# A change to a kernel

A Trainium2 kernel in raw Bass. Each change is traced through the code before it is run; then its result is given, and at the end why.

## The inputs

From the reference program:

~~~python
kernel_name = 'mk_conv_preact_d2_conv_nhwc512_r4_dd1042'
_drawn_inputs = setup_inputs
def setup_inputs(seed: int=0):
    np.random.seed(seed)
    _w = jnp.asarray
    def _rec_inputs():
        import jax
        import jax.numpy as jnp
        _gk = jax.random.key(seed)
        x = -0.0002091 + 1 * jax.random.normal(jax.random.fold_in(_gk, 1), (16, 28, 28, 128), jnp.float32)
        return x
    x = _rec_inputs()
    def _L0_conv_setup():
        import jax, jax.numpy as jnp
        import numpy as np
        from jax import lax
        NUM_GROUPS = 32
        key = jax.random.key(seed)
        kx, kw = jax.random.split(key)
        B, H, Wd, Cin = (16, 28, 28, 128)
        filters = 128
        x = jax.random.normal(kx, (B, H, Wd, Cin), dtype=jnp.float32)
        W = jax.random.normal(kw, (3, 3, Cin // NUM_GROUPS, filters), dtype=jnp.float32) * 0.05
        return {'x': x, 'W': W}
    _L0_conv_all = _L0_conv_setup()
    _L0_conv_in = {k: v for k, v in _L0_conv_all.items() if k in ('W',)}
    del _L0_conv_all
    def _L1_conv_setup():
        import jax, jax.numpy as jnp
        import numpy as np
        DIM = 128
        HEADS = 16
        HEAD_DIM = DIM // HEADS
        K = 7
        R = (K - 1) // 2
        SCALE = HEAD_DIM ** (-0.5)
        key = jax.random.key(seed)
        k0, k1, k2, k3 = jax.random.split(key, 4)
        x = jax.random.normal(k0, (8, 56, 56, DIM), jnp.float32)
        w_qkv = jax.random.normal(k1, (DIM, 3 * DIM), jnp.float32) * 0.02
        b_qkv = jnp.zeros((3 * DIM,), jnp.float32)
        rpb = jax.random.normal(k2, (HEADS, 2 * K - 1, 2 * K - 1), jnp.float32) * 0.02
        w_proj = jax.random.normal(k3, (DIM, DIM), jnp.float32) * 0.02
        b_proj = jnp.zeros((DIM,), jnp.float32)
        return {'x': x, 'w_qkv': w_qkv, 'b_qkv': b_qkv, 'rpb': rpb, 'w_proj': w_proj, 'b_proj': b_proj}
    _L1_conv_all = _L1_conv_setup()
    _L1_conv_in = {k: v for k, v in _L1_conv_all.items() if k in ('w_qkv', 'b_qkv', 'rpb', 'w_proj', 'b_proj')}
    del _L1_conv_all
    return {'x': x, 'L0_conv_W': _L0_conv_in['W'], 'L1_conv_w_qkv': _L1_conv_in['w_qkv'], 'L1_conv_b_qkv': _L1_conv_in['b_qkv'], 'L1_conv_rpb': _L1_conv_in['rpb'], 'L1_conv_w_proj': _L1_conv_in['w_proj'], 'L1_conv_b_proj': _L1_conv_in['b_proj']}
def setup_inputs(seed=0):
    import zlib
    import numpy as np
    out = dict(_drawn_inputs(seed))
    spreads = {'L1_conv_b_qkv': (0.0, 0.416), 'L1_conv_b_proj': (0.0, 0.1)}
    factors = {'L1_conv_w_qkv': 8.0, 'L1_conv_rpb': 8.0, 'L1_conv_w_proj': 2.697}
    for name, (base, spread) in spreads.items():
        noise = np.random.default_rng([zlib.crc32(name.encode()), seed]).standard_normal(out[name].shape)
        drawn = base * np.exp(spread * noise) if base else spread * noise
        out[name] = jnp.asarray(drawn.astype(out[name].dtype))
    for name, factor in factors.items():
        out[name] = (out[name] * factor).astype(out[name].dtype)
    return out
~~~

## The kernel

This version passes the check below. Parts that the changes do not touch are left out, as marked.

~~~python
from contextlib import ExitStack
import concourse.bass as bass
from concourse import mybir
IMAGES, SIDE, CH = 16, 28, 128
POS = SIDE * SIDE
HEADS, HEAD_DIM = 16, 8
WIN, REACH = 7, 3
TABLE = 2 * WIN - 1
HALF = POS // 2
HALF_ROWS = SIDE // 2
NORM_GROUP = 4
PAD = SIDE + 2
PIECES, PIECE = 7, POS // 7
PATCH = 8
ROWS_OF_PATCHES = SIDE // 2
OUTER_PATCHES = 3 * ROWS_OF_PATCHES
MIDDLE_PATCHES = ROWS_OF_PATCHES // 2
PATCHES = OUTER_PATCHES + MIDDLE_PATCHES
CHUNK_Q = PATCH * PATCHES
TILES = 16
OUTER_W, MIDDLE_W, MIDDLE_COL = 16, 10, 9
OUTER_COL = (0, SIDE - OUTER_W)
STRIP = PAD * OUTER_W
MIDDLE_AT = 2 * STRIP
VALUES = MIDDLE_AT + 320
MIDDLE_FIRST, MIDDLE_ROWS = (0, 12), 19
CHUNK_KEYS = STRIP + 192
PAIRS = ((0, 0), (0, 1), (1, 0), (1, 1), (0, 2), (2, 0))
HEAD_ROWS = len(PAIRS) * HEAD_DIM
PEAK_ROW = 2 * HEAD_ROWS
HEAD_PAIRS = HEADS // 2
WINDOWS = 14
X_RING = 4
OUTER_KINDS = (0, 1, 2, 12, 13)
NEG = -1.0e30
CHUNK_BANKS = 9
PATCH_KEYS = 80
BIAS_PATCHES = 25
def outer_window(rt):
    return min(max(rt - 1, 0), 11)
def tile_of(a, n):
    if n < ROWS_OF_PATCHES:
        u = outer_window(n)
        return 3 * n, 3, 2 * u * OUTER_W, a * STRIP + 2 * u * OUTER_W, u
    first, count, row = middle_tile(a, n)
    return (first, count, STRIP + (row + 1 - MIDDLE_FIRST[a]) * MIDDLE_W, MIDDLE_AT + (row + 1) * MIDDLE_W, n - 2)
def middle_tile(a, n):
    return {(0, 14): (42, 4, 0), (0, 15): (46, 3, 5), (1, 14): (42, 3, 11), (1, 15): (45, 4, 17)}[a, n]
def bias_kinds(a):
    out, at = [], a * BIAS_COLS // 2
    for n in (*OUTER_KINDS, 14, 15):
        count = tile_of(a, n)[1]
        out.append((n, at, count))
        at += HEADS * PATCH * count
    return out
BIAS_COLS = 2 * HEADS * PATCH * (3 * len(OUTER_KINDS) + MIDDLE_PATCHES)
def bias_at(a, n):
    kind = n if n in (0, 1, 12, 13, 14, 15) else 2
    return next(at for m, at, _ in bias_kinds(a) if m == kind)
def kind_of_row(rt):
    return OUTER_KINDS.index(rt if rt in OUTER_KINDS else 2)
def patch_bank(a, b):
    if b < 7:
        return 6 * b, 6, (0 if b == 0 else 12 if b == 6 else 6)
    n = 14 + b - 7
    first, count, _ = middle_tile(a, n)
    return first, count, 18 + first - OUTER_PATCHES
def patch_keys(a, t):
    if t >= OUTER_PATCHES:
        rt = MIDDLE_PATCHES * a + t - OUTER_PATCHES
        return STRIP + (2 * outer_window(rt) - MIDDLE_FIRST[a]) * MIDDLE_W, 0, MIDDLE_W
    rt, j = divmod(t, 3)
    return 2 * outer_window(rt) * OUTER_W, PATCH_COL[a][j], OUTER_W
PATCH_COL = ((0, 1, 5), (1, 5, 6))
LEFT, WHOLE, RIGHT = (0, 0, 0), (0, 1, 1), (1, 2, 6)
PATCH_SOURCES = [(r, source) for r in range(len(OUTER_KINDS)) for source in (LEFT, WHOLE, RIGHT)]
def patch_source(a, i):
    if i >= 18:
        return kind_of_row(MIDDLE_PATCHES * a + i - 18), WHOLE
    r, j = divmod(i, 3)
    return (0, 1, 2, 2, 3, 4)[r], {(0, 0): LEFT, (1, 2): RIGHT}.get((a, j), WHOLE)
SEL_OUTER = TABLE * OUTER_W
SEL_MIDDLE_FIRST = -4
SEL_MIDDLE = 24 * MIDDLE_W
SEL_COLS = 24 * SEL_OUTER + 4 * SEL_MIDDLE
TABLE_SPLIT = 7
TABLE_PARTS = (TABLE_SPLIT * TABLE, (TABLE - TABLE_SPLIT) * TABLE)
def query_of(a, n, q, j):
    r, c = divmod(q, 4)
    if n < ROWS_OF_PATCHES:
        return 2 * n + r, 16 * a + 4 * j + c
    first = middle_tile(a, n)[0] - OUTER_PATCHES
    return 2 * (MIDDLE_PATCHES * a + first + j) + r, 12 + c
def selection_at(a, n, q, j):
    row, col = query_of(a, n, q, j)
    if n < ROWS_OF_PATCHES:
        first = 2 * outer_window(n) - 1
        return (12 * a + col - 16 * a) * SEL_OUTER + (first - row + WIN - 1) * OUTER_W
    first = middle_tile(a, n)[2]
    return 24 * SEL_OUTER + (col - 12) * SEL_MIDDLE + (first - row + WIN - 1 - SEL_MIDDLE_FIRST) * MIDDLE_W
C_ID, C_GROUP, C_HEAD, C_OUT, CONSTS = 0, 128, 256, 272, 276
# ... lines 102 to 112 left out
        for n, at, count in bias_kinds(a):
# ... lines 114 to 133 left out
                k = dw - (WIN - 1) + 12 + c4 - MIDDLE_COL
                if 0 <= k < MIDDLE_W:
                    sel[part, entry, 24 * SEL_OUTER + c4 * SEL_MIDDLE + (dh - SEL_MIDDLE_FIRST) * MIDDLE_W + k] = 1
    return c, window, (sel * BF16_ONE).astype(np.uint16)
def build(nc, x, conv_w, w_qkv, b_qkv, rpb, w_proj, b_proj, const, window, select, out):
    F32, BF16 = mybir.dt.float32, mybir.dt.bfloat16
    ALU, ACT, AX = mybir.AluOpType, mybir.ActivationFunctionType, mybir.AxisListType
    SCALE = float(HEAD_DIM) ** -0.5
    x_mid = nc.dram_tensor("x_mid", (IMAGES, CH, POS), F32, kind="Internal").ap()
    q_parts = nc.dram_tensor("q_parts", (2, 2, len(PAIRS), HEAD_DIM, HEAD_PAIRS, 2 * CHUNK_Q), BF16, kind="Internal").ap()
    k_parts = nc.dram_tensor("k_parts", (2, 2, len(PAIRS), HEAD_DIM, HEAD_PAIRS, 2 * CHUNK_KEYS), BF16, kind="Internal").ap()
    sums = nc.dram_tensor("sums", (2, 8, 2 * CHUNK_Q), F32, kind="Internal").ap()
    ctx = ExitStack()
    with ctx:
        def sb(name, shape, dt=F32):
            return ctx.enter_context(nc.sbuf_tensor(name, shape, dt))
        cst = sb("cst", [128, CONSTS])
        identb = sb("identb", [128, 128], BF16)
        wqkv = sb("wqkv", [128, 3 * CH])
        wqk = sb("wqk", [128, 2, CH])
# ... lines 154 to 161 left out
        S = sb("S", [128, 4, 512])
        VT = sb("VT", [128, 4, 4, 64])
        mcol = sb("mcol", [128, PATCHES], BF16)
        masked = sb("masked", [128, 2, 256])
        halves = sb("halves", [128, 2, 128])
        packed = sb("packed", [128, PATCHES])
# ... lines 168 to 175 left out
        area = [sb("area0", [128, IMAGES * POS]), sb("area1", [128, 13032])]
        def part(i, first, size, dt=F32):
            v = area[i][:, first:first + size]
            return v if dt == F32 else v.bitcast(dt)
        X = area[0][:, :].rearrange("p (i n) -> p i n", n=POS)
# ... lines 181 to 190 left out
        KP, QP = HEAD_PAIRS * CHUNK_KEYS // 2, HEAD_PAIRS * CHUNK_Q
        key_rows = [part(0, i * KP, KP, BF16).rearrange("p (g k) -> p g k", g=HEAD_PAIRS) for i in range(2)]
        query_rows = [part(0, 2 * KP + i * QP, QP, BF16).rearrange("p (g h q t) -> p g h q t", g=HEAD_PAIRS, h=2, q=PATCH)
                      for i in range(2)]
# ... lines 195 to 197 left out
        k1 = [part(1, 4480 + i * CHUNK_KEYS, CHUNK_KEYS, BF16) for i in range(2)]
        k23 = [part(1, 5824 + i * CHUNK_KEYS, CHUNK_KEYS, BF16) for i in range(2)]
        normed = part(1, 7520, 2 * CHUNK_Q)
        V = [part(1, 8512 + i * VALUES, VALUES) for i in range(2)]
        qf = part(1, 11072, POS)
        qparts = [part(1, 11856 + i * CHUNK_Q, CHUNK_Q, BF16) for i in range(3)]
        KINDS = [(a, n, at, count) for a in range(2) for n, at, count in bias_kinds(a)]
        def turned_bias(k):
            return PS[:, k % 8, 0:64].bitcast(BF16)
        PS = ctx.enter_context(nc.psum_tensor("PS", [128, 8, 512], F32))
        SCORE, SUM, VALUE, PEAK, MISC = 0, 2, 4, 5, 6
        ROWS_IN = 16 * 4
        CREDIT = {"xin_kept": X_RING, "conv_added": 4, "weighted": 4, "selected": 2, "half": 2,
                  "value_out": 1, "summed": 1, "normed": 1, "out_done": 1}
        EACH = {"misc_in": 20, "misc_out": 20, "rows_in": 4 * ROWS_IN, "middle_in": 64, "scores": 64, "biased": 64, "probs": 64,
                "weighted": 64, "selected": 64, "half": 64, "summed": 64, "qbd": 4, "qbd_too": 4, "peak_in": 4 * CHUNK_BANKS,
                "peak_out": 4 * CHUNK_BANKS, "value_in": 4 * WINDOWS, "value_out": 4 * WINDOWS,
                "lead": 6, "rest": 12, "second": 6, "third": 12, "k_stored": 192, "q_stored": 192,
                "sums_out": 128, "packed_in": 64, "recip": 4, "recip_out": 64, "den_in": 128, "normed": 4,
                "xa_in": 32, "xr_in": 32, "residual": 2, "out_done": 32, "xn_ready": 2}
        s = {name: ctx.enter_context(nc.semaphore("s_" + name)) for name in (
            *EACH, "init", "spaces", "weights", "scratch", "warm", "cleared", "x_mid_out", "pool_loaded", "const_in", "loaded",
            "xin_in0", "xin_in1", "xin_in2", "xin_in3", "xin_turned", "xin_kept", "table_in", "table_split",
            "table_picked", "table_kept", "rounded", "turned", "placed", "dve_chain", "mean_in", "mean_sum", "var_in",
            "var_sum", "sqrt_in", "sqrt_out", "padded_ready", "conv", "conv_added", "first_stats")}
        def wait(eng, name, k, j=None, each=None):
            k += CREDIT.get(name, 0)
            assert k >= 0 if j is None else k > 0, (name, k)
            eng.wait_ge(s[name], k if j is None else j * (each or EACH[name]) + k)
        ident, group = cst[:, C_ID:C_ID + 128], cst[:, C_GROUP:C_GROUP + 128]
        MEAN, RSTD = 0, 1
        INITS, SPACES, WEIGHTS = 10, 5, 3
        SMALL_LOADS, POOL_LOADS = 16 * 5, 16 * (4 + 9 + 2 + 1)
        MISC_IMAGE, MISC_FIRST = 10, 6
        block = ctx.enter_context(nc.Block())
        Q, KEY, VAL = range(3)
        PROJECTED = {0: (KEY, 0), 1: (KEY, 1), 3: (Q, 0), 5: (Q, 1), 26: (VAL, 0), 28: (VAL, 1)}
        MISC_PROJECT, MISC_TURN = 13, 24
        SPREAD = ({12: (0, 1), 13: (2,), 14: (3,), 15: (4,), 0: (8, 9, 10), 1: (11, 12, 13), 2: (14, 15)},
                  {12: (0,), 13: (1,), 14: (2,), 15: (3,), 0: (9, 10), 1: (12, 13), 2: (14, 15)})
        SPREAD_TOO = ({12: (5,), 13: (6, 7)}, {12: (4,), 13: (5,), 14: (6, 7), 0: (8,), 1: (11,)})
        def spread_for(split, a, late):
            return [h for n, heads in split[1 - a if late else a].items() for h in heads if (n < 12) == late]
        FIRST_BANK, RECIPROCAL, NORMALIZE, NEXT_IMAGE, RESIDUAL = 3, 6, 12, 30, 20
        K_PIECE, Q_PIECE = CHUNK_KEYS // 2, CHUNK_Q
        LEAD = {3: ("k", 0), 5: ("k", 1), 7: ("q", 0)}
        SECOND = {8: ("k", 0), 10: ("k", 1), 14: ("q", 0)}
        REST = {4: ("k", 0), 5: ("k", 1), 6: ("k", 2), 7: ("k", 3), 8: ("q", 0), 9: ("q", 1)}
        THIRD = {10: ("k", 0), 11: ("k", 1), 12: ("k", 2), 13: ("k", 3), 17: ("q", 0), 18: ("q", 1)}
        def misc_project(c):
            return MISC_FIRST + MISC_IMAGE * (c // 2) + (9 if c % 2 else 4 if c < 2 * IMAGES else 0)
        def misc_qkv(i, which, half):
            at = 2 * (KEY, Q, VAL).index(which) + half
            return MISC_IMAGE * (i - 1) + MISC_FIRST + at + (3 if which == VAL else 0) if i else at
        def misc_turn(i, part):
            return MISC_FIRST + MISC_IMAGE * i + (5 if i < IMAGES else 1) + part
        def new_window(n):
            w = tile_of(0, n)[4]
            return w if n == 0 or tile_of(0, n - 1)[4] != w else None
        def window_for_next(c, n):
            c, n = (c, n + 1) if n + 1 < TILES else (c + 1, 0)
            w = new_window(n)
            return None if w is None else (c, n, WINDOWS * c + w)
        def tiles_until(w):
            c, k = divmod(w, WINDOWS)
            return TILES * c + max(n for n in range(TILES) if tile_of(0, n)[4] == k) + 1
        @block.sync
        def _(sp):
# ... lines 266 to 269 left out
            for k in range(3):
                order = "(g l d o) -> l d g o" if k < 2 else "(l d g o) -> l d g o"
                sp.dma_start(bqkv[:, k:k + 1], b_qkv[CH * k:CH * (k + 1)].rearrange(order, l=2, d=HEAD_DIM, o=1),
                             allow_slow_non_contiguous=True).then_inc(s["loaded"], 16)
            sp.dma_start(bproj[:, :], b_proj.rearrange("(p o) -> p o", o=1)).then_inc(s["loaded"], 16)
            with nc.sync.Fori(0, IMAGES // X_RING - 1) as j:
                for b in range(X_RING):
                    wait(sp, "xin_turned", b + 1, j, X_RING)
                    sp.dma_start(xin[b], x[X_RING * j + X_RING + b].rearrange("(k p) c -> p k c", p=PIECE)
                                 ).then_inc(s[f"xin_in{b}"], 16)
            with nc.sync.Fori(0, IMAGES // 2) as j:
                for b in range(2):
                    wait(sp, "conv_added", 2 * b + 2, j, 4)
                    sp.dma_start(x_mid[2 * j + b], X[:, 2 * j + b, :]).then_inc(s["x_mid_out"], 16)
            def load_next(img):
                sp.dma_start(xa[:, :], x_mid[img]).then_inc(s["xa_in"], 16)
            def load_residual(img):
                sp.dma_start(xr[:, :], x_mid[img]).then_inc(s["xr_in"], 16)
            def store_parts(j, i, third):
                def store(parts, to, pair, slots, done):
                    for slot in slots:
                        sp.dma_start(to.rearrange("l s d g n -> s l (d g) n")[slot], parts[PAIRS[slot][pair]]
                                     ).then_inc(s[done], 16)
                keys = ((k1[i % 2], k23[0], k23[1]), k_parts[i % 2], 1)
                queries = (qparts, q_parts[i % 2], 0)
                slots = [[slot for slot, pair in enumerate(PAIRS) if (pair[which] == 2) == third] for which in range(2)]
                if third:
                    wait(sp, "third", 6 * i + 6, j)
                else:
                    wait(sp, "second", 3 * i + 2, j)
                store(*keys, slots[1], "k_stored")
                if not third:
                    wait(sp, "second", 3 * i + 3, j)
                store(*queries, slots[0], "q_stored")
            def fill_queries(j, c):
                if c % 2 == 0:
                    wait(sp, "q_stored", 96 * (c // 2 + 1), j)
                for l in range(2):
                    sp.dma_start(query_rows[c % 2][HEAD_ROWS * l:HEAD_ROWS * (l + 1), :, l, :, :].rearrange("r g q t -> r g (q t)"),
                                 q_parts[c // 2 % 2, l].rearrange("s d g (a n) -> a (s d) g n", a=2)[c % 2]
                                 ).then_inc(s["rows_in"], 16)
            def fill_keys(j, c):
                if c % 2 == 0:
                    wait(sp, "k_stored", 96 * (c // 2 + 1), j)
                sp.dma_start(key_rows[c % 2][0:PEAK_ROW],
                             k_parts[c // 2 % 2].rearrange("l s d g (a n) -> a (l s d) g n", a=2)[c % 2]
                             ).then_inc(s["rows_in"], 16)
            def move_maxima(j, c, middle):
                banks, patches = ((CHUNK_BANKS, slice(OUTER_PATCHES, PATCHES)) if middle
                                  else (CHUNK_BANKS - 2, slice(0, OUTER_PATCHES)))
                wait(sp, "peak_out", c * CHUNK_BANKS + banks, j)
                row = query_rows[c % 2][PEAK_ROW:PEAK_ROW + 1].rearrange("o g h q t -> o (g h q) t")
                sp.dma_start(row[:, :, patches], mcol[:, patches]).then_inc(s["middle_in" if middle else "rows_in"], 16)
            def collect_denominators(j, c):
                to = sums[(c + 1) % 2]
                wait(sp, "summed", TILES * c, j)
                for g in range(2):
                    sp.dma_start(to[4 * g:4 * g + 4, :],
                                 sel[64 * g + 32:64 * g + 64:HEAD_DIM, (c + 1) % 2, :, :, :].rearrange("p g q t -> p (g q t)")
                                 ).then_inc(s["sums_out"], 16)
                wait(sp, "sums_out", 32 * (c + 1), j)
                sp.dma_start(packed[:, :], to.rearrange("h n -> (h n)").rearrange("(p n) -> p n", p=128)
                             ).then_inc(s["packed_in"], 16)
            def spread_reciprocals(j, c):
                to = sums[(c + 1) % 2]
                wait(sp, "recip", c + 1, j)
                sp.dma_start(to.rearrange("h n -> (h n)").rearrange("(p n) -> p n", p=128), packed[:, :]
                             ).then_inc(s["recip_out"], 16)
                wait(sp, "recip_out", 16 * (c + 1), j)
                for g in range(2):
                    src = to[4 * g:4 * g + 4, :].unsqueeze(1).broadcast_to([4, HEAD_DIM, 2 * CHUNK_Q])
                    sp.dma_start(den[64 * g:64 * g + 32, :], src).then_inc(s["den_in"], 16)
            def store(j, i, img):
                wait(sp, "misc_out", misc_turn(i, 1) + 1, j)
                sp.dma_start(out[img].rearrange("(k p) c -> p k c", p=PIECE), ot[:, :, :]).then_inc(s["out_done"], 16)
            sp.wait_ge(s["x_mid_out"], 16 * IMAGES)
            load_next(0)
            sp.wait_ge(s["spaces"], SPACES)
            store_parts(None, 0, False)
            store_parts(None, 0, True)
            sp.wait_ge(s["xn_ready"], 1)
            load_next(1)
            fill_queries(None, 0)
            fill_keys(None, 0)
            sp.wait_ge(s["table_picked"], len(KINDS))
            load_residual(IMAGES - 1)
            move_maxima(None, 0, False)
            move_maxima(None, 0, True)
            sp.wait_ge(s["scores"], 1)
            with nc.sync.Fori(0, IMAGES // 2) as j:
                for c in range(4):
                    i = c // 2
                    collect_denominators(j, c)
                    if c % 2:
                        store_parts(j, i + 1, True)
                    else:
                        fill_queries(j, c + 1)
                    spread_reciprocals(j, c)
                    fill_keys(j, c + 1)
                    if c % 2:
                        fill_queries(j, c + 1)
                    move_maxima(j, c + 1, False)
                    move_maxima(j, c + 1, True)
                    if c % 2 == 0:
                        load_next((2 * j + i + 2) % IMAGES)
                        store_parts(j, i + 1, False)
                    else:
                        store(j, i, (2 * j + i + IMAGES - 1) % IMAGES)
                        load_residual(2 * j + i)
            collect_denominators(None, 2 * IMAGES)
            spread_reciprocals(None, 2 * IMAGES)
            store(None, IMAGES, IMAGES - 1)
            wait(sp, "out_done", 16 * (IMAGES + 1))
        @block.gpsimd
        def _(pool):
            nc.gpsimd.memset(wproj[:, :, :], 0.0).then_inc(s["cleared"], 1)
            for ap, value in ((padded[0], 0.0), (padded[1], 0.0), (den[:, :], 1.0)):
                nc.gpsimd.memset(ap, value).then_inc(s["cleared"], 1)
            pool.wait_ge(s["cleared"], 1)
            for g in range(4):
# ... lines 390 to 397 left out
            for i in range(2):
                first = TABLE_SPLIT * i
                rows = rpb[:, first:first + TABLE_PARTS[i] // TABLE, :]
                pool.dma_start(table[i], rows.rearrange("h a b -> (a b) h"), allow_slow_non_contiguous=True).then_inc(s["table_in"], 16)
            pool.wait_ge(s["first_stats"], 4 * IMAGES)
            pool.wait_ge(s["padded_ready"], IMAGES + 2)
            pool.wait_ge(s["x_mid_out"], 16 * IMAGES)
            for ap in (kf, V[0], V[1]):
                nc.gpsimd.memset(ap, 0.0).then_inc(s["spaces"], 1)
            for a in range(2):
                nc.gpsimd.memset(part(0, 2 * KP + a * QP, QP), 0.0).then_inc(s["spaces"], 1)
            def add_heads(j, c, n):
                t0, count = tile_of(c % 2, n)[:2]
                T = TILES * c + n
                q = PATCH * count
                wait(pool, "selected", T + 1, j)
                if n == 0:
                    wait(pool, "normed", c, j)
                m = masked[:, n % 2, 0:8 * q].rearrange("p (g h q) -> p g h q", g=2, h=4)
                h = halves[:, n % 2, 0:4 * q].rearrange("p (g h q) -> p g h q", g=2, h=2)
                nc.gpsimd.tensor_tensor(h, m[:, :, 0:2, :], m[:, :, 2:4, :], ALU.add).then_inc(s["half"], 1)
# ... lines 419 to 422 left out
            def add_residual(j, i, img):
                wait(pool, "misc_out", misc_project(2 * i) + 1, j)
                wait(pool, "xr_in", 16 * (i + 1), j)
                nc.gpsimd.tensor_tensor(yo[:, :], yo[:, :], xr[:, :], ALU.add).then_inc(s["residual"], 1)
            def subtract_lead(j, i, kind, piece):
                a, h = divmod(piece, 2)
                if kind == "k":
                    wait(pool, "lead", 3 * i + a + 1, j)
                    v, at = kf[:, a, :], slice(K_PIECE * h, K_PIECE * (h + 1))
                    lead = k1[i % 2][:, CHUNK_KEYS * a + at.start:CHUNK_KEYS * a + at.stop]
                else:
                    wait(pool, "lead", 3 * i + 3, j)
                    v, at = qf, slice(Q_PIECE * piece, Q_PIECE * (piece + 1))
                    lead = qparts[0][:, at]
                nc.gpsimd.tensor_tensor(v[:, at], v[:, at], lead, ALU.subtract).then_inc(s["rest"], 1)
            def subtract_second(j, i, kind, piece):
                a, h = divmod(piece, 2)
                if kind == "k":
                    wait(pool, "second", 3 * i + a + 1, j)
                    at = slice(CHUNK_KEYS * a + K_PIECE * h, CHUNK_KEYS * a + K_PIECE * (h + 1))
                    v, second, third = kf[:, a, K_PIECE * h:K_PIECE * (h + 1)], k23[0][:, at], k23[1][:, at]
                else:
                    wait(pool, "second", 3 * i + 3, j)
                    at = slice(Q_PIECE * piece, Q_PIECE * (piece + 1))
                    v, second, third = qf[:, at], qparts[1][:, at], qparts[2][:, at]
                nc.gpsimd.tensor_tensor(third, v, second, ALU.subtract).then_inc(s["third"], 1)
# ... lines 449 to 470 left out
        def _(act):
# ... lines 472 to 479 left out
            for k in range(2):
                act.wait_ge(s["sqrt_in"], k + 1)
                nc.scalar.activation(small[:, 4, :], small[:, 3, :], ACT.Sqrt).then_inc(s["sqrt_out"], 1)
            act.wait_ge(s["loaded"], SMALL_LOADS)
            nc.scalar.mul(bqkv[:, 0:1], bqkv[:, 0:1], SCALE).then_inc(s["weights"], 1)
            for which in range(2):
# ... lines 486 to 488 left out
            def misc(j, k):
                wait(act, "misc_in", k + 1, j)
                return PS[:, MISC + k % 2, 0:HALF]
            def keep(dst, src, func, **kw):
                for d, p in zip(dst, src):
                    last = nc.scalar.activation(d, p, func, **kw)
                last.then_inc(s["misc_out"], 1)
            def keep_qkv(j, i, which, half):
                p = misc(j, misc_qkv(i, which, half)).rearrange("p (r c) -> p r c", c=SIDE)
                if which == Q:
# ... lines 499 to 508 left out
                    if i and half == 0:
                        wait(act, "third", 6 * i, j)
                    keep(dst, src, ACT.Identity, scale=SCALE, bias=bqkv[:, 0:1])
                    return
                inner = slice(1 + HALF_ROWS * half, 1 + HALF_ROWS * (half + 1))
                all_rows = slice(0, HALF_ROWS)
                dst, src = [], []
                def piece(buf, w, col, to, rows):
                    dst.append(buf.rearrange("p (r c) -> p r c", c=w)[:, to, :])
                    src.append(p[:, rows, col:col + w])
# ... lines 519 to 523 left out
                else:
# ... lines 525 to 530 left out
                    if i and half == 0:
                        wait(act, "third", 6 * i - 2, j)
                keep(dst, src, ACT.Identity, bias=bqkv[:, which:which + 1])
            def keep_lead(j, i, kind, a):
                if kind == "k":
                    wait(act, "misc_out", misc_qkv(i, KEY, 1) + 1, j)
                    dst, src = k1[i % 2][:, CHUNK_KEYS * a:CHUNK_KEYS * (a + 1)], kf[:, a, :]
                else:
                    wait(act, "misc_out", misc_qkv(i, Q, 1) + 1, j)
                    if i:
                        wait(act, "qbd", 2 * i, j)
                    dst, src = qparts[0], qf
                nc.scalar.activation(dst, src, ACT.Copy).then_inc(s["lead"], 1)
            def keep_second(j, i, kind, a):
                if kind == "k":
                    wait(act, "rest", 6 * i + 2 * (a + 1), j)
                    dst, src = k23[0][:, CHUNK_KEYS * a:CHUNK_KEYS * (a + 1)], kf[:, a, :]
                else:
                    wait(act, "rest", 6 * i + 6, j)
                    dst, src = qparts[1], qf
                nc.scalar.activation(dst, src, ACT.Copy).then_inc(s["second"], 1)
            def spread_too(j, c, heads):
                order = spread_for(SPREAD_TOO, c % 2, False) + spread_for(SPREAD_TOO, c % 2, True)
                if heads[0] == order[0]:
                    wait(act, "lead", 3 * (c // 2) + 3, j)
                    if c:
                        wait(act, "peak_in", CHUNK_BANKS * c, j)
                for h in heads:
                    last = nc.scalar.activation(Qbd[:, h, :, :], qparts[0].rearrange("p (a q t) -> p a q t", a=2, q=PATCH)[:, c % 2],
                                                ACT.Copy, scale=cst[:, C_HEAD + h:C_HEAD + h + 1])
                if heads[-1] == order[-1]:
                    last.then_inc(s["qbd_too"], 1)
            def keep_value(j, w):
                wait(act, "value_in", w + 1, j)
                if j is not None:
                    wait(act, "weighted", tiles_until(w - 4), j)
                nc.scalar.activation(VT[:, w % 4, :, 0:32],
                                     PS[:, VALUE, 0:128].rearrange("p (g c) -> p g c", g=4),
                                     ACT.Copy).then_inc(s["value_out"], 1)
            def exponentials(j, c, n):
                cols = HEADS * PATCH * tile_of(c % 2, n)[1]
                wait(act, "biased", TILES * c + n + 1, j)
                nc.scalar.activation(S[:, n % 4, 0:cols], S[:, n % 4, 0:cols], ACT.Exp).then_inc(s["probs"], 1)
            def keep_projection(j, c):
                a = (c + 1) % 2
                p = misc(j, misc_project(c)).rearrange("p (q t) -> p q t", q=PATCH)
                img = yo[:, :].rearrange("p (t r c) -> p t r c", r=2, c=SIDE)
                dst, src = [], []
                for r in range(2):
                    for half in range(2):
                        dst.append(img[:, 7 * half:7 * half + 7, r, 16 * a:16 * a + 12].rearrange("p t (j c) -> p t j c", j=3))
                        src.append(p[:, 4 * r:4 * r + 4, 21 * half:21 * half + 21].rearrange("p c (t j) -> p t j c", j=3))
                dst.append(img[:, 7 * a:7 * a + 7, :, 12:16].rearrange("p t r c -> p r t c"))
                src.append(p[:, :, OUTER_PATCHES:PATCHES].rearrange("p (r c) t -> p r t c", r=2))
                keep(dst, src, ACT.Identity, bias=bproj[:, 0:1])
            def keep_turned(j, i, part):
                k = misc_turn(i, part)
                misc(j, k)
                if part == 0:
                    wait(act, "out_done", 16 * i, j)
                count = 4 - part
                keep([ot[:, 4 * part:4 * part + count, :]],
                     [PS[0:PIECE, MISC + k % 2, 0:CH * count].rearrange("p (k c) -> p k c", c=CH)], ACT.Copy)
            act.wait_ge(s["spaces"], SPACES)
            act.wait_ge(s["warm"], 1)
            nc.scalar.activation(scratch[:, 0:1], scratch[:, 0:1], ACT.Exp)
            for which in (KEY, Q, VAL):
# ... lines 598 to 636 left out
        def _(dve):
            dve_steps = [0]
            def link(ins):
                dve_steps[0] += 1
                ins.then_inc(s["dve_chain"], 1)
                dve.wait_ge(s["dve_chain"], dve_steps[0])
# ... lines 643 to 676 left out
            def normalize(dst, src, img, done):
                nc.vector.tensor_scalar(dst, src.rearrange("p (r c) -> p r c", c=SIDE),
                                        small[:, MEAN, :].unsqueeze(2)[:, img, :], small[:, RSTD, :].unsqueeze(2)[:, img, :],
                                        ALU.subtract, ALU.mult).then_inc(s[done], 1)
# ... lines 681 to 692 left out
                        nc.vector.tensor_tensor(xh, xh, PS[:, 2 * b + half, 0:HALF], ALU.add).then_inc(s["conv_added"], 1)
# ... lines 694 to 701 left out
            def next_image(j, i, img):
                wait(dve, "xa_in", 16 * (i + 1), j)
                if i:
                    wait(dve, "misc_in", misc_qkv(i - 1, VAL, 1) + 1, j)
                normalize(xn[:, :].rearrange("p (r c) -> p r c", c=SIDE), xa[:, :], img, "xn_ready")
# ... lines 707 to 734 left out
            def place_patches(k):
                r, (a, j, col) = PATCH_SOURCES[k]
                dve.wait_ge(s["turned"], k + 1)
                src = turned_bias(k).rearrange("p (r c) -> p r c", c=OUTER_W)[:, :, col:col + MIDDLE_W]
                slots = [(b, i) for b in range(2) for i in range(BIAS_PATCHES) if patch_source(b, i) == (r, (a, j, col))]
                for b, i in slots:
                    last = nc.vector.tensor_copy(biasp[:, b, i, :].rearrange("p (r c) -> p r c", c=MIDDLE_W), src)
                last.then_inc(s["placed"], 1)
# ... lines 743 to 750 left out
            for k in range(len(PATCH_SOURCES) - 2, len(PATCH_SOURCES)):
                place_patches(k)
            dve.wait_ge(s["placed"], len(PATCH_SOURCES))
            nc.vector.memset(small[:, 2, 0:1], 0.0).then_inc(s["init"], 1)
            dve.wait_ge(s["init"], INITS)
            def spread(j, c, heads):
                if heads[0] == 0:
                    if c % 2 == 0:
                        wait(dve, "lead", 3 * (c // 2) + 3, j)
                    if c:
                        wait(dve, "peak_in", CHUNK_BANKS * c, j)
                for h in heads:
                    last = nc.vector.tensor_scalar(Qbd[:, h, :, :], qparts[0].rearrange(
                        "p (a q t) -> p a q t", a=2, q=PATCH)[:, c % 2], cst[:, C_HEAD + h:C_HEAD + h + 1], None, ALU.mult)
                if heads[-1] == HEADS - 1:
                    last.then_inc(s["qbd"], 1)
            def maxima(j, c, b):
                first, count, _ = patch_bank(c % 2, b)
                wait(dve, "peak_in", CHUNK_BANKS * c + b + 1, j)
                if c and b == CHUNK_BANKS - 2:
                    wait(dve, "middle_in", 16 * c, j)
                nc.vector.tensor_reduce(out=mcol[:, first:first + count],
                                        in_=PS[:, PEAK, 0:PATCH_KEYS * count].rearrange("p (t k) -> p t k", k=PATCH_KEYS),
                                        axis=AX.X, op=ALU.max).then_inc(s["peak_out"], 1)
            def add_bias(j, c, n):
                cols = HEADS * PATCH * tile_of(c % 2, n)[1]
                T = TILES * c + n
                wait(dve, "scores", T + 1, j)
                wait(dve, "weighted", T - 3, j)
                at = bias_at(c % 2, n)
                nc.vector.tensor_tensor(S[:, n % 4, 0:cols], PS[:, SCORE + n % 2, 0:cols], bias[:, at:at + cols], ALU.add
                                        ).then_inc(s["biased"], 1)
            def select_heads(j, c, n):
                q = PATCH * tile_of(c % 2, n)[1]
                T = TILES * c + n
                wait(dve, "weighted", T + 1, j)
                wait(dve, "half", T - 1, j)
                src = PS[:, SUM + n % 2, 0:8 * q].rearrange("p (g h q) -> p g h q", g=2, h=4)
                mask = cst[:, C_OUT:C_OUT + 4].unsqueeze(1).unsqueeze(3).broadcast_to([128, 2, 4, q])
                nc.vector.tensor_tensor(masked[:, n % 2, 0:8 * q].rearrange("p (g h q) -> p g h q", g=2, h=4), src, mask,
                                        ALU.mult).then_inc(s["selected"], 1)
            def invert(j, c):
                wait(dve, "packed_in", 16 * (c + 1), j)
                nc.vector.reciprocal(packed[:, :], packed[:, :]).then_inc(s["recip"], 1)
            def divide(j, c):
                wait(dve, "den_in", 32 * (c + 1), j)
                wait(dve, "misc_in", misc_project(c - 1) + 1, j)
                nc.vector.tensor_tensor(normed[:, :], sel[:, (c + 1) % 2, :, :, :].rearrange("p g q t -> p (g q t)"),
                                        den[:, :], ALU.mult).then_inc(s["normed"], 1)
            spread(None, 0, spread_for(SPREAD, 0, False) + spread_for(SPREAD, 0, True))
            for b in range(CHUNK_BANKS):
                maxima(None, 0, b)
# ... lines 803 to 826 left out
        def _(pe):
            mm = nc.tensor.matmul
            pe.wait_ge(s["const_in"], 16)
            with nc.tensor.Fori(0, IMAGES // X_RING) as j:
                for b in range(X_RING):
                    pe.wait_ge(s[f"xin_in{b}"], j * 16 + 16)
                    wait(pe, "xin_kept", b + 1 - X_RING, j, X_RING)
                    for k in range(PIECES):
                        o = PS[:, 2 * b + k // 4, PIECE * (k % 4):PIECE * (k % 4) + PIECE]
                        last = nc.tensor.transpose(o, xin[b][:, k, :], cst[0:PIECE, C_ID:C_ID + PIECE])
                    last.then_inc(s["xin_turned"], 1)
            def group_sums(k):
                pe.wait_ge(s["mean_in"], k + 1)
                mm(PS[:, PEAK, 0:IMAGES], group, mv[:, :, 0], start=True, stop=True).then_inc(s["mean_sum"], 1)
                pe.wait_ge(s["var_in"], k + 1)
                mm(PS[:, PEAK, 0:IMAGES], group, small[:, 2, :], start=True, stop=True).then_inc(s["var_sum"], 1)
            group_sums(0)
            with nc.tensor.Fori(0, IMAGES // 2) as j:
                for b in range(2):
                    pe.wait_ge(s["padded_ready"], j * 2 + b + 1)
                    image = padded[b].rearrange("p (r c) -> p r c", c=PAD)
                    for half in range(2):
                        wait(pe, "conv_added", 2 * b + half - 3, j, 4)
                        for tap in range(9):
                            r, c = tap // 3 + HALF_ROWS * half, tap % 3
# ... lines 852 to 854 left out
            group_sums(1)
            def project_qkv(j, i, which, half):
                k = misc_qkv(i, which, half)
                if which == KEY and half == 0:
                    wait(pe, "xn_ready", i + 1, j)
                if k > 1:
                    wait(pe, "misc_out", k - 1, j)
                weights = wqk[:, which, :] if which < VAL else wqkv[:, CH * VAL:CH * (VAL + 1)]
                mm(PS[:, MISC + k % 2, 0:HALF], weights, xn[:, HALF * half:HALF * half + HALF],
                   start=True, stop=True).then_inc(s["misc_in"], 1)
            pe.wait_ge(s["loaded"], SMALL_LOADS)
            pe.wait_ge(s["weights"], WEIGHTS)
# ... lines 867 to 870 left out
            for k, (a, n, at, count) in enumerate(KINDS):
                if k < 2:
                    wait(pe, "conv_added", 2 * IMAGES)
                    pe.wait_ge(s["sqrt_in"], 2)
                    wait(pe, "misc_out", MISC_FIRST)
                else:
                    pe.wait_ge(s["table_kept"], k - 1)
# ... lines 878 to 885 left out
                last.then_inc(s["table_picked"], 1)
            pe.wait_ge(s["table_kept"], len(KINDS))
            for k in range(len(PATCH_SOURCES)):
                pe.wait_ge(s["rounded"], k + 1)
# ... lines 890 to 892 left out
            def turn_values(j, c, n, w):
                if n == 0 and c % 2 == 0:
                    wait(pe, "misc_out", misc_qkv(c // 2, VAL, 1) + 1, j)
                if w:
                    wait(pe, "value_out", w, j)
                key = tile_of(c % 2, n)[3]
                nc.tensor.transpose(PS[:, VALUE, 0:128], V[c // 2 % 2][:, key:key + 128], ident
                                    ).then_inc(s["value_in"], 1)
            def score_tile(j, c, n):
                a, T = c % 2, TILES * c + n
                t0, count, key = tile_of(a, n)[:3]
                if n == 0:
                    wait(pe, "rows_in", ROWS_IN * (c + 1), j)
                if n == 2:
                    wait(pe, "middle_in", 16 * (c + 1), j)
                if T > 1:
                    wait(pe, "biased", T - 1, j)
                cols = 2 * PATCH * count
                for g in range(HEAD_PAIRS):
                    last = mm(PS[:, SCORE + n % 2, cols * g:cols * (g + 1)], key_rows[a][0:PEAK_ROW + 1, g, key:key + 128],
                              query_rows[a][0:PEAK_ROW + 1, g, :, :, t0:t0 + count], start=True, stop=True)
                last.then_inc(s["scores"], 1)
            def patch_scores(j, c, b):
                a = c % 2
                first, count, table_first = patch_bank(a, b)
                if b == 0:
                    wait(pe, "qbd", c + 1, j)
                    wait(pe, "qbd_too", c + 1, j)
                    if a == 0:
                        wait(pe, "lead", 3 * (c // 2) + 2, j)
                wait(pe, "peak_out", CHUNK_BANKS * c + b, j)
                mm(PS[:, PEAK, 0:PATCH_KEYS * count], identb[:, :], biasp[:, a, table_first:table_first + count, :],
# ... lines 925 to 933 left out
            def weigh(j, c, n):
                T = TILES * c + n
                _, count, _, _, w = tile_of(c % 2, n)
                w += WINDOWS * c
                q = 4 * PATCH * count
                wait(pe, "probs", T + 1, j)
                if new_window(n) is not None:
                    wait(pe, "value_out", w + 1, j)
                wait(pe, "selected", T - 1, j)
                for g in range(4):
                    at = q * (g // 2)
                    last = mm(PS[64 * (g % 2):64 * (g % 2) + 64, SUM + n % 2, at:at + q], VT[:, w % 4, g, :],
                              S[:, n % 4, q * g:q * (g + 1)], start=True, stop=True)
                last.then_inc(s["weighted"], 1)
            def project_out(j, c, g):
                k = misc_project(c)
                if g == 0:
                    wait(pe, "normed", c + 1, j)
                    wait(pe, "misc_out", k - 1, j)
                last = mm(PS[:, MISC + k % 2, 0:CHUNK_Q], wproj[:, g, :], normed[:, CHUNK_Q * g:CHUNK_Q * (g + 1)],
                          start=g == 0, stop=g == 1)
                if g:
                    last.then_inc(s["misc_in"], 1)
            def turn_image(j, i, part):
                k = misc_turn(i, part)
                if part == 0:
                    wait(pe, "residual", i + 1, j)
                wait(pe, "misc_out", k - 1, j)
                for p in range(4 - part):
                    at = PIECE * (4 * part + p)
                    last = nc.tensor.transpose(PS[0:PIECE, MISC + k % 2, CH * p:CH * p + CH], yo[:, at:at + PIECE], ident)
                last.then_inc(s["misc_in"], 1)
# ... lines 966 to 996 left out
def kernel(x, L0_conv_W, L1_conv_w_qkv, L1_conv_b_qkv, L1_conv_rpb, L1_conv_w_proj, L1_conv_b_proj):
# ... lines 998 to 1008 left out
    aps = [nc.dram_tensor(n, a.shape, mybir.dt.from_np(a.dtype), kind="ExternalInput").ap() for n, a in given.items()]
    out = nc.dram_tensor("out", (IMAGES, POS, CH), mybir.dt.float32, kind="ExternalOutput").ap()
# ... lines 1011 to 1014 left out
~~~

## The check

Each version is built for the chip and then run in the instruction-level simulator with its race detector on. The run must end, and the outputs must be finite and agree with the reference within bounds. A version can fail by a data race, a semaphore race, a deadlock, NaN or inf, wrong values, a read of memory that it has not written, or a refusal by the build. The simulator fills memory that was never written with NaN and refuses most reads of bytes that still belong to an earlier tile. The race detector takes semaphore waits and drains, with what follows from them, as order. Queue order serves between TensorE's matmuls and transposes, except in the row-tile case below; on another engine it does not order a compute instruction's write after an earlier compute instruction's read, whatever the distance. It also counts as data races, when nothing orders them, two engines on one PSUM bank and 32-partition quadrant, reads included; two matmuls from different row tiles of one tiling mode into one bank and quadrant; and two Pool instructions in which different Q7 cores both read or both write the same 16 partitions, the cores being counted from each operand's start partition. A wait on an engine's compute instruction covers its earlier compute instructions. Most reads of SBUF or PSUM bytes last written under another tensor's name are refused, padding included.

## Change 1, to the kernel above

~~~diff
--- before.py
+++ after.py
@@ -26,8 +26,8 @@
 MIDDLE_FIRST, MIDDLE_ROWS = (0, 12), 19
 CHUNK_KEYS = STRIP + 192
 PAIRS = ((0, 0), (0, 1), (1, 0), (1, 1), (0, 2), (2, 0))
-HEAD_ROWS = len(PAIRS) * HEAD_DIM
-PEAK_ROW = 2 * HEAD_ROWS
+SLOT_ROWS = 2 * HEAD_DIM
+PEAK_ROW = len(PAIRS) * SLOT_ROWS
 HEAD_PAIRS = HEADS // 2
 WINDOWS = 14
 X_RING = 4
@@ -140,8 +140,6 @@
     ALU, ACT, AX = mybir.AluOpType, mybir.ActivationFunctionType, mybir.AxisListType
     SCALE = float(HEAD_DIM) ** -0.5
     x_mid = nc.dram_tensor("x_mid", (IMAGES, CH, POS), F32, kind="Internal").ap()
-    q_parts = nc.dram_tensor("q_parts", (2, 2, len(PAIRS), HEAD_DIM, HEAD_PAIRS, 2 * CHUNK_Q), BF16, kind="Internal").ap()
-    k_parts = nc.dram_tensor("k_parts", (2, 2, len(PAIRS), HEAD_DIM, HEAD_PAIRS, 2 * CHUNK_KEYS), BF16, kind="Internal").ap()
     sums = nc.dram_tensor("sums", (2, 8, 2 * CHUNK_Q), F32, kind="Internal").ap()
     ctx = ExitStack()
     with ctx:
@@ -206,14 +204,13 @@
             return PS[:, k % 8, 0:64].bitcast(BF16)
         PS = ctx.enter_context(nc.psum_tensor("PS", [128, 8, 512], F32))
         SCORE, SUM, VALUE, PEAK, MISC = 0, 2, 4, 5, 6
-        ROWS_IN = 16 * 4
+        ROWS_IN = 16 * 3 * len(PAIRS)
         CREDIT = {"xin_kept": X_RING, "conv_added": 4, "weighted": 4, "selected": 2, "half": 2,
                   "value_out": 1, "summed": 1, "normed": 1, "out_done": 1}
-        EACH = {"misc_in": 20, "misc_out": 20, "rows_in": 4 * ROWS_IN, "middle_in": 64, "scores": 64, "biased": 64, "probs": 64,
+        EACH = {"misc_in": 20, "misc_out": 20, "rows_in0": 2 * ROWS_IN, "rows_in1": 2 * ROWS_IN, "outer_in": 64, "middle_in": 64, "scores": 64, "biased": 64, "probs": 64,
                 "weighted": 64, "selected": 64, "half": 64, "summed": 64, "qbd": 4, "qbd_too": 4, "peak_in": 4 * CHUNK_BANKS,
                 "peak_out": 4 * CHUNK_BANKS, "value_in": 4 * WINDOWS, "value_out": 4 * WINDOWS,
-                "lead": 6, "rest": 12, "second": 6, "third": 12, "k_stored": 192, "q_stored": 192,
-                "sums_out": 128, "packed_in": 64, "recip": 4, "recip_out": 64, "den_in": 128, "normed": 4,
+                "lead": 6, "rest": 12, "second": 6, "third": 12, "packed_in": 128, "recip": 4, "recip_out": 64, "den_in": 128, "normed": 4,
                 "xa_in": 32, "xr_in": 32, "residual": 2, "out_done": 32, "xn_ready": 2}
         s = {name: ctx.enter_context(nc.semaphore("s_" + name)) for name in (
             *EACH, "init", "spaces", "weights", "scratch", "warm", "cleared", "x_mid_out", "pool_loaded", "const_in", "loaded",
@@ -285,51 +282,36 @@
                 sp.dma_start(xa[:, :], x_mid[img]).then_inc(s["xa_in"], 16)
             def load_residual(img):
                 sp.dma_start(xr[:, :], x_mid[img]).then_inc(s["xr_in"], 16)
-            def store_parts(j, i, third):
-                def store(parts, to, pair, slots, done):
-                    for slot in slots:
-                        sp.dma_start(to.rearrange("l s d g n -> s l (d g) n")[slot], parts[PAIRS[slot][pair]]
-                                     ).then_inc(s[done], 16)
-                keys = ((k1[i % 2], k23[0], k23[1]), k_parts[i % 2], 1)
-                queries = (qparts, q_parts[i % 2], 0)
-                slots = [[slot for slot, pair in enumerate(PAIRS) if (pair[which] == 2) == third] for which in range(2)]
-                if third:
-                    wait(sp, "third", 6 * i + 6, j)
-                else:
-                    wait(sp, "second", 3 * i + 2, j)
-                store(*keys, slots[1], "k_stored")
-                if not third:
-                    wait(sp, "second", 3 * i + 3, j)
-                store(*queries, slots[0], "q_stored")
+            def fill_keys(j, c):
+                a, i = c % 2, c // 2
+                wait(sp, "third", 6 * i + 4, j)
+                parts = (k1[i % 2], k23[0], k23[1])
+                for slot, (_, part) in enumerate(PAIRS):
+                    sp.dma_start(key_rows[a][SLOT_ROWS * slot:SLOT_ROWS * (slot + 1)],
+                                 parts[part][:, CHUNK_KEYS * a:CHUNK_KEYS * (a + 1)]).then_inc(s[f"rows_in{a}"], 16)
             def fill_queries(j, c):
-                if c % 2 == 0:
-                    wait(sp, "q_stored", 96 * (c // 2 + 1), j)
-                for l in range(2):
-                    sp.dma_start(query_rows[c % 2][HEAD_ROWS * l:HEAD_ROWS * (l + 1), :, l, :, :].rearrange("r g q t -> r g (q t)"),
-                                 q_parts[c // 2 % 2, l].rearrange("s d g (a n) -> a (s d) g n", a=2)[c % 2]
-                                 ).then_inc(s["rows_in"], 16)
-            def fill_keys(j, c):
-                if c % 2 == 0:
-                    wait(sp, "k_stored", 96 * (c // 2 + 1), j)
-                sp.dma_start(key_rows[c % 2][0:PEAK_ROW],
-                             k_parts[c // 2 % 2].rearrange("l s d g (a n) -> a (l s d) g n", a=2)[c % 2]
-                             ).then_inc(s["rows_in"], 16)
+                a, i = c % 2, c // 2
+                wait(sp, "third", 6 * i + 6, j)
+                for slot, (part, _) in enumerate(PAIRS):
+                    for l in range(2):
+                        first = SLOT_ROWS * slot + HEAD_DIM * l
+                        sp.dma_start(query_rows[a][first:first + HEAD_DIM, :, l, :, :].rearrange("r g q t -> r g (q t)"),
+                                     qparts[part][64 * l:64 * l + 64, CHUNK_Q * a:CHUNK_Q * (a + 1)]
+                                     ).then_inc(s[f"rows_in{a}"], 16)
+            def rows_free(j, c):
+                wait(sp, "scores", TILES * (c - 1), j)
             def move_maxima(j, c, middle):
                 banks, patches = ((CHUNK_BANKS, slice(OUTER_PATCHES, PATCHES)) if middle
                                   else (CHUNK_BANKS - 2, slice(0, OUTER_PATCHES)))
                 wait(sp, "peak_out", c * CHUNK_BANKS + banks, j)
                 row = query_rows[c % 2][PEAK_ROW:PEAK_ROW + 1].rearrange("o g h q t -> o (g h q) t")
-                sp.dma_start(row[:, :, patches], mcol[:, patches]).then_inc(s["middle_in" if middle else "rows_in"], 16)
+                sp.dma_start(row[:, :, patches], mcol[:, patches]).then_inc(s["middle_in" if middle else "outer_in"], 16)
             def collect_denominators(j, c):
-                to = sums[(c + 1) % 2]
                 wait(sp, "summed", TILES * c, j)
                 for g in range(2):
-                    sp.dma_start(to[4 * g:4 * g + 4, :],
+                    sp.dma_start(packed[64 * g:64 * g + 64, :],
                                  sel[64 * g + 32:64 * g + 64:HEAD_DIM, (c + 1) % 2, :, :, :].rearrange("p g q t -> p (g q t)")
-                                 ).then_inc(s["sums_out"], 16)
-                wait(sp, "sums_out", 32 * (c + 1), j)
-                sp.dma_start(packed[:, :], to.rearrange("h n -> (h n)").rearrange("(p n) -> p n", p=128)
-                             ).then_inc(s["packed_in"], 16)
+                                 ).then_inc(s["packed_in"], 16)
             def spread_reciprocals(j, c):
                 to = sums[(c + 1) % 2]
                 wait(sp, "recip", c + 1, j)
@@ -345,12 +327,12 @@
             sp.wait_ge(s["x_mid_out"], 16 * IMAGES)
             load_next(0)
             sp.wait_ge(s["spaces"], SPACES)
-            store_parts(None, 0, False)
-            store_parts(None, 0, True)
+            fill_keys(None, 0)
+            fill_queries(None, 0)
+            fill_keys(None, 1)
+            fill_queries(None, 1)
             sp.wait_ge(s["xn_ready"], 1)
             load_next(1)
-            fill_queries(None, 0)
-            fill_keys(None, 0)
             sp.wait_ge(s["table_picked"], len(KINDS))
             load_residual(IMAGES - 1)
             move_maxima(None, 0, False)
@@ -359,23 +341,22 @@
             with nc.sync.Fori(0, IMAGES // 2) as j:
                 for c in range(4):
                     i = c // 2
+                    if c:
+                        rows_free(j, c + 1)
+                        fill_keys(j, c + 1)
+                        fill_queries(j, c + 1)
                     collect_denominators(j, c)
-                    if c % 2:
-                        store_parts(j, i + 1, True)
-                    else:
-                        fill_queries(j, c + 1)
                     spread_reciprocals(j, c)
-                    fill_keys(j, c + 1)
-                    if c % 2:
-                        fill_queries(j, c + 1)
                     move_maxima(j, c + 1, False)
                     move_maxima(j, c + 1, True)
                     if c % 2 == 0:
                         load_next((2 * j + i + 2) % IMAGES)
-                        store_parts(j, i + 1, False)
                     else:
                         store(j, i, (2 * j + i + IMAGES - 1) % IMAGES)
                         load_residual(2 * j + i)
+                rows_free(j, 5)
+                fill_keys(j, 5)
+                fill_queries(j, 5)
             collect_denominators(None, 2 * IMAGES)
             spread_reciprocals(None, 2 * IMAGES)
             store(None, IMAGES, IMAGES - 1)
@@ -539,6 +520,7 @@
                     wait(act, "misc_out", misc_qkv(i, Q, 1) + 1, j)
                     if i:
                         wait(act, "qbd", 2 * i, j)
+                        wait(act, "rows_in1", ROWS_IN * i, j)
                     dst, src = qparts[0], qf
                 nc.scalar.activation(dst, src, ACT.Copy).then_inc(s["lead"], 1)
             def keep_second(j, i, kind, a):
@@ -790,7 +772,7 @@
                 nc.vector.tensor_tensor(masked[:, n % 2, 0:8 * q].rearrange("p (g h q) -> p g h q", g=2, h=4), src, mask,
                                         ALU.mult).then_inc(s["selected"], 1)
             def invert(j, c):
-                wait(dve, "packed_in", 16 * (c + 1), j)
+                wait(dve, "packed_in", 32 * (c + 1), j)
                 nc.vector.reciprocal(packed[:, :], packed[:, :]).then_inc(s["recip"], 1)
             def divide(j, c):
                 wait(dve, "den_in", 32 * (c + 1), j)
@@ -902,7 +884,8 @@
                 a, T = c % 2, TILES * c + n
                 t0, count, key = tile_of(a, n)[:3]
                 if n == 0:
-                    wait(pe, "rows_in", ROWS_IN * (c + 1), j)
+                    wait(pe, f"rows_in{a}", ROWS_IN * (c // 2 + 1), j)
+                    wait(pe, "outer_in", 16 * (c + 1), j)
                 if n == 2:
                     wait(pe, "middle_in", 16 * (c + 1), j)
                 if T > 1:
~~~

### Trace

1. Hunks in order.
- Constants: `SLOT_ROWS` = 16, `PEAK_ROW` = 6·16 = 96.
- DRAM `q_parts` and `k_parts` go.
- `ROWS_IN` becomes 288. `rows_in` splits into `rows_in0`, `rows_in1` and `outer_in`; `k_stored`, `q_stored` and `sums_out` go; `packed_in` becomes 128 per trip.
- `store_parts` goes. `fill_keys` and `fill_queries` copy SBUF to SBUF from `k1`, `k23`, `qparts`. `rows_free` is new. `move_maxima` increments `outer_in`. `collect_denominators` writes `packed` directly.
- The sync prologue fills chunks 0 and 1. In the loop, fills of c+1 come first for c = 1..3, and chunk 5 is filled last.
- `keep_lead` for queries adds a wait on `rows_in1`; `invert` waits for 32 per chunk; `score_tile` waits on `rows_in{a}` and `outer_in`.

2. Layout. `PEAK_ROW` was 2·48 = 96 and stays 96, so the peak row and the operand height of 97 keep their place. A key slot copies 128 source partitions, ordered (l d g), into [16, 8, 672], so row 16·slot + 8l + d gets group g. A query copy takes partitions 64l..64l+63, ordered (d g), to rows 16·slot + 8l + d, column h = l. Both operands use the row order (slot, l, d), and `PAIRS` indexes queries by its first entry and keys by its second, as before. The other h column of a query row must be zero: Pool memsets both whole `query_rows` areas, and `sp.wait_ge(s["spaces"], SPACES)` precedes the fills. The contraction is a permutation of the old one.

3. Are the copies legal? The two sides differ in shape with equal counts: 128·672 = 16·8·672 and 64·392 = 8·8·392. The retained `mcol[:, patches]` copy pairs [128, 42] with [1, 128, 42], SBUF to SBUF. Each new side steps partitions only in dim 0, which is what the Trainium skill's DMA page demands of an SBUF pattern. The (q t) merge has strides 49 and 1 with t = 49, hence contiguous. Nothing is refused here.

4. `packed`. Source [4, 784] per g, destination [64, 49]: both 3136 elements. Source row h of the eight lands at rows 16h..16h+15, as the old flat DRAM view gave, so `spread_reciprocals` restores the same order. Two copies of 16 give 32 per chunk; `invert` waits 32(c+1) plus 128j. The tail, c = 32, needs 1056 = 8·128 + 32. Does the write meet an older access of `packed`? The previous `spread_reciprocals` waits `recip` and then `recip_out` on the same queue, so both reciprocal and store are complete. `sums` is now first written by the reciprocal store: its previous broadcast read, two chunks back, ended before `divide` signalled `normed`, which precedes the `summed` count that sync awaits.

5. Row counts. Six key copies and twelve query copies make 18·16 = 288. For parity 0, chunks 0, 2, 4 need 288, 576, 864 at j = 0. Parity 1 has 288 from the prologue, 576 from fill 3, 864 from fill 5. At trip j, `score_tile` wants 576j + 288(c//2 + 1), so every wait covers all fills issued so far for its parity. Can a later fill help meet an earlier wait? `rows_free(j, c+1)` waits `scores` at 16c, which means chunk c−1 of the same parity has passed its row wait and finished scoring. That line closes both the semaphore question and the overwrite of `key_rows` and `query_rows`.

6. Chunk 1 at c = 0 and chunk 5. At j = 0 buffer 1 is first used by the prologue. Fill 5 waits `rows_free(j, 5)`, i.e. 64 scores in this trip, so chunk 3 is finished. `move_maxima(j, 1, ...)` in the next trip writes row 96 of buffer 1 after that wait. For c = 1..3 the same trip's `rows_free` precedes it.

7. Source readiness. Keys wait `third` at 6i + 4: four key pieces in `THIRD`, each downstream of `second` and `rest`. Queries wait 6i + 6. Prologue i = 0 needs 6. Fill 4 and 5 at j = 7 need 84 + 18, which the removed `store_parts(j, 2, True)` also awaited, so that work is produced.

8. Source reuse is the main suspicion: DMAs now read `qparts` and `k23` much later. Query leads of image i overwrite `qparts[0]`; the added line waits `rows_in1` for 288i, all odd-chunk copies through image i−1. At j = 0 image 1 needs 288 (prologue), image 2 needs 576 (fill 3); at j = 1 image 1 needs 864 (fill 5). Those counts include the key copies. `LEAD` puts q at step 7, before `SECOND` at 8, 10 and 14, so ACT's writes of `k23[0]` and `qparts[1]` follow the wait; Pool's third parts wait on `second`.

9. Does the even chunk's fill have a guard? Its semaphore `rows_in0` is not awaited by ACT, and issue order does not give DMA completion. PE waits `rows_in0` before scoring chunk 2i. ACT's `exponentials` of that chunk wait `biased`, which waits `scores`, and the projection of the next image passes through PE too. The ACT and PE loop drivers are left out; with the printed step tables the chain reaches the step-7 lead. `k1` alternates by image, and its reuse lies a whole image after that guard. So the sources stay intact.

10. `mcol` reuse: maxima of the next chunk need the outer copy complete. PE awaits `outer_in` 16(c+1) at n = 0, and later patch banks lead through `peak_in` to DVE. Middle patches retain `middle_in`. The next `outer_in` increment needs later `peak_out`, so it follows the PE wait.

11. Deadlock: at c = 1 sync waits thirds of steps 17 and 18 before collecting. Besides `selected` and its own `half`, Pool's `add_heads` at that point needs only the earlier `normed` (credit 1), and `invert`/`divide` sit at 6 and 12 of chunk 1, later than those thirds. For fill 3, sync needs chunk 1's scores and the c = 1 store, whose turn is at step 24; ACT blocks on fill 3 only at step 7 of chunk 2. Fill 5 meets the next trip's step 7 likewise. No cycle appears.

12. Early fills of buffer 1 overwrite old X bytes. X was stored (`x_mid_out`), and `third` is downstream of DVE's normalization. The unseen view definitions cannot be checked, but these areas lie in `area[0]`, under one tensor name. Removed `HEAD_ROWS` has no remaining printed use.

13. Forecast: no fault is established. The riskiest access is the direct odd-chunk read of `qparts` and `k23`, closed by `wait(act, "rows_in1", ROWS_IN * i, j)`; residual risk lies in the left-out loop drivers and views.

Verdict before the run: it passes the check (chance of passing: 84 in 100).

### Result

The version failed with a semaphore race.

~~~text
SemaphoreRace: The program ends on core 0 but no engine of the core is ordered after these semaphore increments. Wait for each on core 0 before the program ends (a plain Pool drain also waits for Pool's own DMAs):
  semaphore $103 s_rows_in1: SP (I-441) (incremented it to 4720), SP (I-442) (incremented it to 4736), SP (I-443) (incremented it to 4752), 8 more, and last SP (I-452) (incremented it to 4896)
~~~

## Trying a fix

The message says that nothing is ordered after the last increments of `s_rows_in1` when the program ends. `ROWS_IN` is 288, six key copies and twelve query copies. The prologue and two fills in each of eight trips make 17 * 288 = 4896. The last fill is `fill_queries(j, 5)` at j = 7: its twelve copies reach 4720 to 4896, which matches I-441 to I-452; the message abbreviates eight of them. They serve chunk 33, which is never scored, and the largest printed wait on that semaphore is 4608, by `score_tile` for chunk 31 and by `keep_lead`. The line at fault is that final odd fill without a closing wait. A repair can await the total. The sync engine's tail does so without altering the loop, and its wait for 4896 covers the key copies too.

~~~diff
--- before.py
+++ after.py
@@ -362,4 +362,5 @@
             store(None, IMAGES, IMAGES - 1)
             wait(sp, "out_done", 16 * (IMAGES + 1))
+            wait(sp, "rows_in1", ROWS_IN * (IMAGES + 1))
         @block.gpsimd
         def _(pool):
~~~

With `j` left out and no credit, the new wait is for exactly 288 * 17 = 4896, the total named by the message. All those copies are already issued when the sync engine reaches it, so it cannot block. The even count is likely awaited by the first tile of chunk 32, since the message names only `s_rows_in1`. The remaining risk is a data race over the reused sources that this report hid, though the waits printed appear to order them. Chance of passing: 85 in 100.

The patched version passed the check.

The run confirms that one wait at the sync queue's end closes the reported race and that the check finds no other fault behind it; it was not made on a chip. The patch cures the fault and gives up nothing of the change, but the eighteen unused copies of the last trip remain. They could instead be left out, so awaiting the total is not the only repair. The remark on the even count was a guess at left-out lines.

## Why change 1 failed

The deciding rule comes from the message: before the program ends, some engine must be ordered after every semaphore increment that a DMA makes. A wait in a trip that never comes does not count. Before the change the loop filled no further than c + 1 = 4, so no odd chunk was loaded past the last scored one. Whether a late increment harms a later execution on a chip is not run; the Trainium skill's DMA page requires a semaphore to be 0 at first DMA use.

The trace in hindsight. Step 5 went wrong. It gave 288, 576 and 864 for parity 1 and concluded that "every wait covers all fills issued so far for its parity". That holds for the waits there are, and the `rows_free` line does answer what the step asked, whether a later fill can help meet an earlier wait. The fault is that the step took this for the whole semaphore question: it did not test whether the last increments had a wait. The forecast in step 13, "no fault is established", rests on that gap.

Step 7 even evaluated "Fill 4 and 5 at j = 7", but asked only for the source counts. Step 11 repeated the gap: "Fill 5 meets the next trip's step 7 likewise" has no next trip at j = 7.

The printed end of the sync queue showed it: `wait(sp, "out_done", 16 * (IMAGES + 1))` names another semaphore, and in the failing version no wait on `rows_in1` followed the last fill there. The patched version adds it.

To carry over. When a change prefetches one chunk further at the end of a loop, add up the DMA increments of each semaphore to the last trip and compare the total with the largest wait on it; a surplus of these that no engine is otherwise ordered after fails this check, even if the data is never used.
